# A change to a kernel

A Trainium2 kernel in raw Bass. Each change is traced through the code before it is run; then its result is given, and at the end why.

## The inputs

The reference program's inputs, by name, type and shape:

~~~text
x: float32 [8, 128, 256]
fside_S2_0: float32 [128]
ctx_2048: float32 [8, 128, 256]
mask_SxS2_bc0: bool [128, 128]
mask_BxS2_bk0: bool [8, 128]
L0_attn_Wq: float32 [256, 256]
L0_attn_Wk: float32 [256, 256]
L0_attn_Wv: float32 [256, 256]
L0_attn_Wo: float32 [256, 256]
L0_attn_bo: float32 [256]
L0_xattn_k: float32 [16, 256]
L0_ffn_shared_w1: float32 [2, 256, 176]
L0_ffn_shared_b1: float32 [2, 176]
L0_ffn_shared_w2: float32 [2, 176, 256]
L0_ffn_shared_b2: float32 [2, 256]
L0_ffn_routed_w1: float32 [16, 256, 176]
L0_ffn_routed_b1: float32 [16, 176]
L0_ffn_routed_w2: float32 [16, 176, 256]
L0_ffn_routed_b2: float32 [16, 256]
L0_ffn_centroids: float32 [16, 256]
L0_ffn_bias: float32 [16]
L1_attn_Wq: float32 [256, 256]
L1_attn_bq: float32 [256]
L1_attn_Wk: float32 [256, 256]
L1_attn_bk: float32 [256]
L1_attn_Wv: float32 [256, 256]
L1_attn_bv: float32 [256]
L1_attn_Wo: float32 [256, 256]
L1_attn_bo: float32 [256]
L1_xattn_Wq: float32 [256, 256]
L1_xattn_bq: float32 [256]
L1_xattn_Wk: float32 [64, 256]
L1_xattn_bk: float32 [64]
L1_xattn_Wv: float32 [64, 256]
L1_xattn_bv: float32 [64]
L1_xattn_Wo: float32 [256, 256]
L1_xattn_bo: float32 [256]
L1_ffn_router_w: float32 [32, 256]
L1_ffn_e_bias: float32 [32]
L1_ffn_W_gate: float32 [32, 256, 128]
L1_ffn_W_up: float32 [32, 256, 128]
L1_ffn_W_down: float32 [32, 128, 256]
L1_ffn_shared_gate: float32 [256, 256]
L1_ffn_shared_up: float32 [256, 256]
L1_ffn_shared_down: float32 [256, 256]
~~~

## The kernel

This version passes the check below. Parts that the changes do not touch are left out, as marked.

~~~python
from contextlib import ExitStack
import concourse.bass as bass
from concourse import mybir
from concourse.alu_op_type import AluOpType as ALU
ACT = mybir.ActivationFunctionType
AX = mybir.AxisListType
F32 = mybir.dt.float32
BF16 = mybir.dt.bfloat16
F16 = mybir.dt.float16
U8 = mybir.dt.uint8
U16 = mybir.dt.uint16
P = 128
B = 8
D = 256
DC = D // P
T = B * P
EPS = 1e-5
NEG = -1.0e30
FAR = -3.0e38
HF = 512
NH = T // HF
CH, CI = 16, 8
NS, NR, FF, KR = 2, 16, 176, 4
NE0 = NS + NR
F0 = NE0 * FF
NB0 = -(-F0 // P)
LAST0 = F0 - (NB0 - 1) * P
# ... lines 28 to 33 stand in the diff
SC = SLOTS // P
SCALE1 = 2.5
ESPAN = [(0, 11), (11, 22), (22, 32)]
WRING = 16
# ... lines 38 to 40 left out
def decoder_kernel(nc, A, out):
    ctx = ExitStack()
    with ctx:
        def sb(name, shape, dt=F32):
            return ctx.enter_context(nc.sbuf_tensor(name, shape, dt))
        sems = {}
        def S(name):
            if name not in sems:
                sems[name] = ctx.enter_context(nc.semaphore(name))
            return sems[name]
        X = sb("X", [P, B, D])
        xn = sb("xn", [P, B, D])
        xnT = sb("xnT", [P, DC, T])
        CT = sb("CT", [P, B, D])
        ctxT = sb("ctxT", [P, DC, T])
        wr0 = sb("wr0", [P, 2064])
        VX = sb("VX", [P, B, 64])
        WTs = [sb(f"WT{i}", [P, 4, DC, D]) for i in range(2)]
        ident = sb("ident", [P, P])
# ... lines 60 to 63 left out
        before = sb("before", [P, P], BF16)
        onesb = sb("onesb", [P, P], BF16)
        slot_iota = sb("slot_iota", [P, CAP])
# ... lines 67 to 71 left out
        ebias = small[:, 29:61]
# ... lines 73 to 81 left out
        mx = sb("mx", [P, 4, 8], BF16)
# ... lines 83 to 106 left out
        att = R2[:, 14976:14976 + 2 * D].rearrange("p (n d) -> p n d", n=2)
# ... lines 108 to 120 left out
        xnT16 = xnT[:, :, :].rearrange("p c t -> p (c t)").bitcast(F16).rearrange("p (n c t) -> p n c t", n=2, c=DC)
        W16a1 = R2[:, 12288:13824].bitcast(F16).rearrange("p (w n c d) -> p w n c d", w=3, n=2, c=DC)
        W16ax = VX[:, :, :].rearrange("p b e -> p (b e)").bitcast(F16).rearrange("p (n c d) -> p n c d", n=2, c=DC)
        W16s1 = WTs[0][:, 0:2, :, :].rearrange("p w c d -> p (w c d)").bitcast(F16).rearrange("p (w n c d) -> p w n c d", w=2, n=2, c=DC)
        cen16 = sb("cen16", [P, 2, DC, NR], F16)
        rw16 = sb("rw16", [P, 2, DC, E1], F16)
# ... lines 127 to 133 left out
        grow = wr0[:, 0:4 * HF].rearrange("p (n t) -> p n t", n=4)
# ... lines 135 to 144 left out
        Pm = R2[:, 0:B * SLOTS // 2].bitcast(F16).rearrange("p (b s) -> p b s", b=B)
        PmT = R2[:, 5120:5120 + SC * T // 2].bitcast(F16).rearrange("p (k t) -> p k t", k=SC)
        Xp = R2[:, 10240:10240 + DC * (SLOTS + 24)].rearrange("p (c s) -> p c s", c=DC)
        Yd = R2[:, 12848:12848 + SC * D].rearrange("p (k d) -> p k d", k=SC)
        Y2 = R2[:, 0:SC * D].bitcast(F16).rearrange("p (n k d) -> p n k d", n=2, k=SC)
# ... lines 150 to 171 stand in the diff
        xh3 = CT[:, 4:8, :].bitcast(F16).rearrange("p r (n d) -> p r n d", n=2)
        xh4 = R1[:, 7680:8192].bitcast(F16).rearrange("p (r n d) -> p r n d", r=2, n=2)
        def high_low(stage, b, n):
            if stage == 5:
                return xs[n][:, b, :]
# ... lines 177 to 183 stand in the diff
        t2 = pb1[:, 320:448].rearrange("p (g a) -> p g a", a=2)
# ... lines 185 to 190 stand in the diff
        gact = ctxT[:, 0, :].rearrange("p (n t) -> p n t", n=2)
        uact = ctxT[:, 1, :].rearrange("p (n t) -> p n t", n=2)
        hs = CT[:, :, :].rearrange("p b d -> p (b d)").rearrange("p (c t) -> p c t", c=DC)
# ... lines 194 to 197 left out
        PS = ctx.enter_context(nc.psum_tensor("PS", [P, 8, 512], F32))
        def bank(i, n=512, parts=P):
            return PS[0:parts, i, 0:n]
# ... lines 201 to 203 left out
        CROSS = dict(n="ax", LM=LMs, H=32, dv=8, upb=4, wt=0, sc=float(8.0 ** -0.5), qb=2, vb=3, ob=4, KS=KSx)
        ATTENTIONS = [SELF0, SELF1, CROSS]
        def past(c, event):
            total = 0
            for a in ATTENTIONS[:ATTENTIONS.index(c)]:
                units = a["upb"] * B
                total += {"qk_ps": 2 * 4, "qk_hi": 2 * 4, "qk": 2 * 4, "stacked": 16 * 12,
                          "s": units, "st": units, "pv": units, "nT": units, "t1": units, "att": units,
                          "lm": 2 * units, "mx": 2 * units, "exp": 2 * units}.get(event, B)
            return total
        FIRST = [(SELF0, 0)]
        SECOND = [(SELF1, 0), (CROSS, CROSS_FROM)]
# ... lines 216 to 220 left out
        def unit_at(run, t, lag):
            for c, start in run:
                u = t - start - lag
                if 0 <= u < units_of(c):
                    return c, u
            return None, None
        def batch_at(run, t, lag):
            c, u = unit_at(run, t, lag)
# ... lines 229 to 231 left out
        def turned_at(run, t):
            c, b = batch_at(run, t, 10)
            if run is FIRST or (c is SELF1 and b < 2):
                return c, b
            c, b = batch_at(run, t, 11)
# ... lines 237 to 242 stand in the diff
            return PS[:, 5, 256:512]
        def unit_heads(c, u):
            if c is CROSS:
# ... lines 246 to 248 left out
        def mask_of(c, b):
            return xmask[:, b, :] if c is CROSS else causal[:, :]
        def first_products(c, half):
            return (1, 0) if c["n"] == "a1" and half == 0 else (0, 1)
        def key_at(c, idx):
            return idx // 4 if c is CROSS else idx
        def turn_at(run, t, lag):
            c, u = unit_at(run, t, lag)
            if c is CROSS:
                return (c, u, past(c, "t1") + u // 2) if u % 2 else (None, None, None)
            return (c, u, past(c, "t1") + u) if c else (None, None, None)
# ... lines 260 to 268 left out
        def dense(piece):
            e, r, first, n, k = piece
# ... lines 271 to 285 left out
        UNITS = ([(blk, half) for half in range(NH) for blk in range(PLAIN)]
                 + [(blk, half) for blk in range(PLAIN, NB0 - TAIL) for half in range(NH)]
                 + [(blk, half) for half in range(NH) for blk in range(NB0 - TAIL, NB0)])
        N0 = len(UNITS)
        HALF_DONE = [max(i for i in range(N0) if UNITS[i][1] == half) for half in range(NH)]
# ... lines 291 to 294 left out
        def summed(half, t):
            return PS[:, 4 + 2 * half + t // 2, t % 2 * 256:t % 2 * 256 + 256]
        def gate_rows(i):
            blk = UNITS[i][0]
            first, last = blk * P, min(F0, (blk + 1) * P)
            return [(e, max(first, e * FF) - first, min(last, (e + 1) * FF) - first)
                    for e in range(NE0) if e * FF < last and (e + 1) * FF > first]
        def gates_loaded(n):
# ... lines 303 to 308 stand in the diff
            def load(dst, src, sem, **kw):
                sp.dma_start(dst, src, **kw).then_inc(S(sem), 16)
            for b in range(B):
                load(X[:, b, :], A["x"][:, b, :], f"x_loaded{b}")
# ... lines 313 to 317 left out
            def stack(c):
                dv = c["dv"]
                for half in range(NH):
                    ts = slice(half * HF, (half + 1) * HF)
                    for n, w in enumerate(first_products(c, half)):
                        to = (QS, c["KS"])[w]
                        for cc in range(DC):
                            sp.wait_ge(S("att_qk_hi"), past(c, "qk_hi") + 4 * half + 2 * n + cc + 1)
                            sp.wait_ge(S("att_qk"), past(c, "qk") + 4 * half + 2 * n + cc + 1)
# ... lines 327 to 329 left out
            def stack_cross(to, src, parts, rows, sem):
                for tile in range(4):
                    for term, part in enumerate(parts):
                        spread(to, 32 * tile + 8 * term, src(tile, rows)[:, part, :], 8, sem)
# ... lines 334 to 342 left out
            for half in range(NH):
                ts = slice(half * HF, (half + 1) * HF)
# ... lines 345 to 347 left out
            def gates(n):
                i = GATED[n]
                ts = slice(UNITS[i][1] * HF, (UNITS[i][1] + 1) * HF)
# ... lines 351 to 372 left out
            for q in range(4):
                ts = slice(q * 256, (q + 1) * 256)
# ... lines 375 to 404 left out
        def _(pool):
            chain = [0]
            def link(ins):
                chain[0] += 1
                ins.then_inc(S("pool_chain"), 1)
                pool.wait_ge(S("pool_chain"), chain[0])
# ... lines 411 to 513 left out
            def block_low(blk):
                m = block_rows(blk)
                pool.wait_ge(S("w16_hi"), 2 * blk + 1)
                g.tensor_tensor(w1s[blk % RINGW][:, 1, :, 0:m], W1[:, :, blk * P:blk * P + m],
                                w1s[blk % RINGW][:, 0, :, 0:m], ALU.subtract).then_inc(S("w16_lo"), 1)
                pool.wait_ge(S("w16_hi"), 2 * blk + 2)
                g.tensor_tensor(w2s[blk % RINGW][0:m, 1, :], W2[0:m, blk, :], w2s[blk % RINGW][0:m, 0, :],
                                ALU.subtract).then_inc(S("w16_lo"), 1)
# ... lines 522 to 545 left out
            attention(SECOND)
            pool.wait_ge(S("att_proj"), 3 * B)
            band(slot_of, slot_of, 0, CAP - 1, [[P, SC], [-CAP, E1]]).then_inc(S("slot_of"), 1)
            for j in range(NH * DC):
                half, ic = divmod(j, DC)
# ... lines 551 to 556 stand in the diff
            chain = [0]
            def link(ins):
                chain[0] += 1
                ins.then_inc(S("act_chain"), 1)
                act.wait_ge(S("act_chain"), chain[0])
            def xnt(stage, b):
                act.wait_ge(S("xnT_ps"), stage * B + b + 1)
                if stage >= 2:
                    s.activation(xnT16[:, :, :, b * P:(b + 1) * P],
                                 turned(stage, b).bitcast(F16).rearrange("p (n c t) -> p n c t", n=2, c=DC),
                                 ACT.Copy).then_inc(S("xnT_ready"), 1)
                    return
                s.activation(xnT[:, :, b * P:(b + 1) * P], turned(stage, b).rearrange("p (c t) -> p c t", c=DC),
                             ACT.Copy).then_inc(S("xnT_ready"), 1)
            def high_part(stage, b):
# ... lines 572 to 575 left out
                s.activation(high_low(stage, b, 0), xn[:, b, :], ACT.Copy).then_inc(S("xh_hi"), 1)
            def weights_high(sem, hi, w):
                s.activation(hi, w, ACT.Copy).then_inc(S(sem + "_hi"), 1)
            def prepare(c, stage):
                i = 0
                for half in range(NH):
# ... lines 582 to 584 left out
                    for w in first_products(c, half):
                        for cc in range(DC):
                            i += 1
                            act.wait_ge(S("att_qk_ps"), past(c, "qk_ps") + i)
# ... lines 589 to 603 left out
            def attention(run):
                for t in steps(run, 13):
# ... lines 606 to 617 left out
                    if c:
                        act.wait_ge(S("att_pv"), number(c, u) + 1)
                        if n >= 2:
                            act.wait_ge(S("att_t1"), n - 1)
                        s.activation(nT[:, n % 2, :], bank(5, 2 * P), ACT.Copy).then_inc(S("att_nT"), 1)
# ... lines 623 to 626 left out
                    if c:
                        n = past(c, "t2") + b
# ... lines 629 to 631 left out
                        s.activation(attT[:, n % 2, :, :], bank(6, 256).rearrange("p (c t) -> p c t", c=DC),
                                     ACT.Copy).then_inc(S("att_attT"), 1)
# ... lines 634 to 636 left out
                    c, u = unit_at(run, t, 2)
                    if c:
                        n = number(c, u)
                        act.wait_ge(S("att_st"), n + 1)
                        if n >= 4:
                            act.wait_ge(S("att_pv"), n - 3)
                        for k in range(2):
# ... lines 644 to 649 stand in the diff
            act.dma_start(small[:, :], A["small"]).then_inc(S("small"), 16)
            act.dma_start(bbc[:, :, :], A["rows"]).then_inc(S("rows"), 16)
            prepare(SELF0, 0)
            attention(FIRST)
            for b in range(B):
                act.wait_ge(S("ln_done"), B + b + 1)
                s.activation(ub[:, b, :], xn[:, b, :], ACT.Copy, scale=skip[:, 0:1]).then_inc(S("xn_skip"), 1)
            def up_high(blk):
# ... lines 658 to 660 left out
                s.activation(w1s[blk % RINGW][:, 0, :, 0:m], W1[:, :, blk * P:blk * P + m],
                             ACT.Copy).then_inc(S("w16_hi"), 1)
            def down_high(blk):
                m = block_rows(blk)
                s.activation(w2s[blk % RINGW][0:m, 0, :], W2[0:m, blk, :], ACT.Copy).then_inc(S("w16_hi"), 1)
# ... lines 666 to 682 left out
            s.activation(rs0, bank(2, B * NR).rearrange("p (b e) -> p b e", b=B), ACT.Sigmoid).then_inc(S("score0"), 1)
            def gates():
                for half in range(NH):
                    act.wait_ge(S("g0T_ps"), half + 1)
                    s.activation(g0T[:, half * HF:(half + 1) * HF], bank(4 + half, parts=NE0),
                                 ACT.Copy).then_inc(S("g0T"), 1)
            for blk in range(3, 6):
                block_high(blk)
            def hidden_high(i):
# ... lines 692 to 700 left out
                s.activation(hg16[0:m, i % 3, 0, :], h, ACT.Copy).then_inc(S("hg_hi"), 1)
# ... lines 702 to 721 left out
                if i == N0 - 2:
                    for b in range(4):
                        high_part(3, b)
# ... lines 725 to 739 stand in the diff
                s.activation(Xp[:, 0, e0 * CAP:e1 * CAP], bank(2 * k, (e1 - e0) * CAP), ACT.Copy).then_inc(S("Xp0"), 1)
            def dense_rows(gr):
                act.wait_ge(S("yp"), gr + 1)
# ... lines 743 to 745 left out
            def onehots(k):
                act.wait_ge(S("PmT_ps"), k + 1)
                s.activation(PmT[:, k, :], PS[:, 6 + k % 2, :].bitcast(F16), ACT.Copy).then_inc(S("PmT"), 1)
            def gate_values(gr):
# ... lines 750 to 752 left out
                s.activation(esig[:, gr % 2], bank(gr % 2).rearrange("p (a w) -> p a w", a=2)[:, :, 0:I1],
                             ACT.Silu).then_inc(S("esig"), 1)
            gate_values(0)
            onehots(0)
            for gr in range(NGR):
# ... lines 758 to 760 left out
                s.activation(ehT[:, gr % 2], bank(2 + gr % 2, 256).rearrange("p (a s) -> p a s", a=2),
                             ACT.Copy).then_inc(S("ehT"), 1)
# ... lines 763 to 776 left out
        def _(dve):
            v = nc.vector
            chain = [0]
            def link(ins):
                chain[0] += 1
                ins.then_inc(S("dve_chain"), 1)
                dve.wait_ge(S("dve_chain"), chain[0])
# ... lines 784 to 788 left out
                v.tensor_tensor(x, x, src, ALU.add).then_inc(S("x_updated"), 1)
# ... lines 790 to 839 left out
            def cross_keys():
                for half in range(NH):
                    ts = slice(half * HF, (half + 1) * HF)
# ... lines 843 to 863 left out
            def cross_queries(q, cc):
                ts = slice(q * 256, (q + 1) * 256)
# ... lines 866 to 868 left out
            def attention(run):
                for t in steps(run, 10):
                    c, u, n = turn_at(run, t, 6)
                    if c:
# ... lines 873 to 877 left out
                        if c is CROSS:
# ... lines 879 to 882 left out
                            v.tensor_tensor(to, o[:, :, 0:dv], r.unsqueeze(2).broadcast_to([P, 16, dv]),
                                            ALU.mult).then_inc(S("att_att"), 1)
                        else:
# ... lines 886 to 889 left out
                            v.tensor_tensor(to, o[:, :, :, 0:dv], r.unsqueeze(3).broadcast_to([P, 4, 2, dv]),
                                            ALU.mult).then_inc(S("att_att"), 1)
                    done, b = batch_at(run, t, 8)
                    if done:
                        stage = STAGE[done["n"]]
                        dve.wait_ge(S("att_proj"), past(done, "proj") + b + 1)
# ... lines 896 to 900 left out
                    c, u = unit_at(run, t, 0)
                    if c:
                        n = number(c, u)
                        if c is not CROSS:
# ... lines 905 to 908 left out
                        for k in range(2):
                            v.tensor_reduce(mx[:, n % 4, 4 * k:4 * k + 4], bank(k).rearrange("p (h k) -> p h k", h=4),
                                            AX.X, ALU.max).then_inc(S("att_mx"), 1)
                    if done:
                        dve.wait_ge(S("x_updated"), stage * B + b + 1)
                        variance(b)
                    c, b = batch_at(run, t, 9)
                    if c:
# ... lines 917 to 922 stand in the diff
            dve.wait_ge(S("ln_done"), 2 * B)
            def skipped(b):
                dve.wait_ge(S("skip_ps"), b + 1)
                v.tensor_tensor(wb[:, b, :], CT[:, b, :], bank(4 + b % 2, 256), ALU.mult).then_inc(S("wb_ready"), 1)
            for h in range(CH):
                for m in range(DC):
# ... lines 929 to 932 left out
                    v.tensor_tensor(z, bank(i % 4).rearrange("p (b j i) -> p b j i", b=B, j=CI),
                                    x1.unsqueeze(2).broadcast_to([P, B, CI, CI]), ALU.mult).then_inc(S("z"), 1)
                    dve.wait_ge(S("z"), i + 1)
                    v.tensor_reduce(oT[:, m, :].rearrange("p (b c) -> p b c", b=B)[:, :, h * CI:(h + 1) * CI],
                                    z, AX.X, ALU.add).then_inc(S("oT"), 1)
# ... lines 938 to 951 left out
            v.memset(sc0[:, :, NR:20], NEG).then_inc(S("pad0"), 1)
# ... lines 953 to 970 left out
            def gated(i):
                if i in GATED:
# ... lines 973 to 977 left out
                    v.tensor_tensor(hg[0:m, i % 3, :], hid[0:m, i % 4, :], grow[0:m, n % 4, :],
                                    ALU.mult).then_inc(S("hg"), 1)
            def hidden_low(i):
# ... lines 981 to 985 left out
                v.tensor_tensor(hg16[0:m, i % 3, 1, :], h, hg16[0:m, i % 3, 0, :],
                                ALU.subtract).then_inc(S("hg16"), 1)
# ... lines 988 to 1006 left out
                if late in (5, 6):
                    for b in range(2 * late - 10, 2 * late - 8):
                        normalise(3, b)
# ... lines 1010 to 1068 stand in the diff
                v.tensor_copy(Xp[:, 1, e0 * CAP:e1 * CAP], bank(2 * k + 1, (e1 - e0) * CAP)).then_inc(S("Xp1"), 1)
            dve.wait_ge(S("slot_of"), 1)
            for hb in range(2):
                dve.wait_ge(S("wslot_ps"), hb + 1)
                for k in range(5):
                    ins = v.tensor_tensor(wprod[:, k, :, :],
                                          PS[:, 6 + hb, k * 96:(k + 1) * 96].rearrange("p (s e) -> p s e", s=3),
                                          slot_of[:, 5 * hb + k, :].unsqueeze(1).broadcast_to([P, 3, E1]), ALU.mult)
                link(ins)
                v.tensor_reduce(wslot[:, 5 * hb:5 * hb + 5], wprod, AX.XY, ALU.add).then_inc(S("wslot"), 1)
# ... lines 1079 to 1084 left out
            for gr in range(NGR):
# ... lines 1086 to 1088 left out
                v.tensor_tensor(eh[:, gr % 2], esig[:, gr % 2],
                                bank(gr % 2).rearrange("p (a w) -> p a w", a=2)[:, :, I1:2 * I1], ALU.mult).then_inc(S("eh"), 1)
# ... lines 1091 to 1093 left out
            for k in range(SC):
                dve.wait_ge(S("y_hi"), k + 1)
                v.scalar_tensor_tensor(Y2[:, 1, k, :], Yd[:, k, :], wslot[:, k:k + 1],
                                       Y2[:, 0, k, :], ALU.mult, ALU.subtract).then_inc(S("y_lo"), 1)
# ... lines 1098 to 1101 left out
        def _(pe):
# ... lines 1103 to 1112 left out
            def xnt(stage, b):
# ... lines 1114 to 1117 left out
                if stage >= 2:
                    pe.wait_ge(S("xh_hi"), split_before(stage) + b + 1)
                    pe.wait_ge(S("xh_lo"), split_before(stage) + b + 1)
                    o_ = turned(stage, b).bitcast(F16).rearrange("p (n c t) -> p n c t", n=2, c=DC)
# ... lines 1122 to 1130 left out
            def three(o_, left, right):
                for dc in range(DC):
                    for p in PRODUCTS:
                        ins = mm(o_, left(p[0], dc), right(p[1], dc), dc == 0 and p == (0, 0), dc == DC - 1 and p == PRODUCTS[-1])
                return ins
            def prepare(c, stage):
                WT = WTs[c["wt"]]
                def queries_or_keys(half, w):
                        pe.wait_ge(S("xnT_ready"), stage * B + 4 * half + 4)
                        for cc in range(DC):
                            if half:
                                pe.wait_ge(S("att_qk"), past(c, "qk") + 4)
                            ts = slice(half * HF, (half + 1) * HF)
# ... lines 1144 to 1184 left out
            def attention(run):
                def mask(c, u):
                    upb = c["upb"]
                    b, first = divmod(u, upb)
# ... lines 1189 to 1205 left out
                def scores(c, u):
                    ts = slice(u // c["upb"] * P, (u // c["upb"] + 1) * P)
# ... lines 1208 to 1223 left out
                def scores_by_key(c, u):
                    n = number(c, u)
                    ts = slice(u // c["upb"] * P, (u // c["upb"] + 1) * P)
# ... lines 1227 to 1258 left out
                pe.wait_ge(S("att_qk"), past(c0, "qk") + 8)
                pe.wait_ge(S("const"), 5)
                products = turned_x = updates = transposed = asked = 0
                for t in steps(run, 12):
# ... lines 1263 to 1273 left out
                    if turned_x:
                        pe.wait_ge(S("xnT_ready"), turned_x)
# ... lines 1276 to 1282 left out
                    if run is SECOND:
# ... lines 1284 to 1287 left out
                    if c:
                        if c is CROSS:
                            pv(c, u - 1)
                        pv(c, u)
                        products = n + 1
                    c, u, n = turn_at(run, t, 5)
                    if c:
# ... lines 1295 to 1300 stand in the diff
                    c, b = batch_at(run, t, 6)
                    if c:
                        n = past(c, "t2") + b
                        pe.wait_ge(S("att_att"), past(c, "att") + 2 * (b + 1))
                        if updates:
                            pe.wait_ge(S("x_updated"), updates)
                        for cc in range(DC):
                            ins = tr(PS[:, 6, cc * P:(cc + 1) * P], att[:, n % 2, cc * P:(cc + 1) * P])
# ... lines 1309 to 1311 left out
                    if c:
                        pe.wait_ge(S("att_attT"), transposed)
                        if updates:
                            pe.wait_ge(S("x_updated"), updates)
                        n = past(c, "t2") + b
                        for cc in range(DC):
# ... lines 1318 to 1325 stand in the diff
            for half in range(NH):
                turn(half)
                pe.wait_ge(S("w_a0"), 16)
# ... lines 1329 to 1353 left out
            pe.wait_ge(S("xnT_ready"), 2 * B)
            for b in range(B):
                if b >= 2:
                    pe.wait_ge(S("x_updated"), B + b - 1)
# ... lines 1358 to 1361 left out
            def up(i):
                blk, half = UNITS[i]
                m = block_rows(blk)
                ts = slice(half * HF, (half + 1) * HF)
# ... lines 1366 to 1408 left out
            pe.wait_ge(S("g0T"), NH)
            pe.wait_ge(S("b_e0"), 16)
            turn, queries_or_keys, values = prepare(SELF1, 3)
            for i in range(N0):
                if 1 <= i < N0 - 3:
                    up(i + 3)
                if i == 2:
                    pe.wait_ge(S("kx_lo"), NH)
# ... lines 1417 to 1424 left out
            pe.wait_ge(S("x_updated"), 3 * B)
            values(0)
            pe.wait_ge(S("att_qk"), past(SELF1, "qk") + 2)
            turn(1)
            for w in first_products(SELF1, 1):
# ... lines 1430 to 1466 stand in the diff
                        for dc in range(DC):
                            ins = mm(bank(2 * k + dc, (e1 - e0) * CAP), xs[part][:, b, dc * P:(dc + 1) * P],
                                     Pm[:, b, e0 * CAP:e1 * CAP], b == 0 and part == 0, b == B - 1 and part == 1)
            ins.then_inc(S("gather_ps"), 1)
            pe.wait_ge(S("w3"), 1)
            for k in range(SC):
                for b in range(B):
                    ins = mm(PS[:, 6 + k // 5, k % 5 * 96:(k % 5 + 1) * 96], Pm[:, b, k * P:(k + 1) * P], w3[:, b, :],
# ... lines 1475 to 1477 left out
            def turn_onehots(k):
# ... lines 1479 to 1482 left out
                o_ = PS[:, 6 + k % 2, :].bitcast(F16)
# ... lines 1484 to 1534 left out
            for b in range(B):
                o_ = bank(b, D)
# ... lines 1537 to 1542 left out
def lay_out(a):
# ... lines 1544 to 1576 left out
    b1 = np.zeros(NB0 * P, np.float32)
# ... lines 1578 to 1592 left out
    gate, up = (a[f"L1_ffn_W_{n}"].reshape(E1, DC, P, I1).transpose(2, 0, 1, 3).reshape(P, E1, DC * I1)
# ... lines 1594 to 1624 left out
~~~

## The check

Each version is built for the chip and then run in the instruction-level simulator with its race detector on. The run must end, and the outputs must be finite and agree with the reference within bounds. A version can fail by a data race, a semaphore race, a deadlock, NaN or inf, wrong values, a read of memory that it has not written, or a refusal by the build. The simulator fills memory that was never written with NaN and refuses most reads of bytes that still belong to an earlier tile.

## Change 1, to the kernel above

~~~diff
--- before.py
+++ after.py
@@ -28,6 +28,7 @@
 E1, I1, NG1, TKG, K1 = 32, 128, 8, 3, 4
 TAIL = 7
 CROSS_FROM = 20
+EARLY = 5
 RINGW = 8
 CAP = -(-5 * T // (4 * E1))
 SLOTS = E1 * CAP
@@ -150,22 +151,19 @@
         w3 = R2[:, 15408:15408 + B * 48].bitcast(F16).rearrange("p (b e) -> p b e", b=B)
         slot_of = R2[:, 15792:15792 + SC * E1].rearrange("p (k e) -> p k e", k=SC)
         wslot = R2[:, 16112:16112 + SC]
-        rs1 = wr0[:, 0:256].rearrange("p (b e) -> p b e", b=B)
-        sb1 = wr0[:, 256:512].rearrange("p (b e) -> p b e", b=B)
-        mk1 = wr0[:, 512:512 + B * 36].rearrange("p (b e) -> p b e", b=B)
-        rp1 = wr0[:, 800:800 + B * 36].rearrange("p (b e) -> p b e", b=B)
         gt1 = wr0[:, 1088:1344].rearrange("p (b e) -> p b e", b=B)
         vl1 = wr0[:, 1344:1600].rearrange("p (b e) -> p b e", b=B)
-        gs1 = wr0[:, 1600:1600 + B * 13].rearrange("p (b e) -> p b e", b=B)
-        gp1 = wr0[:, 1704:1704 + B * 13].rearrange("p (b e) -> p b e", b=B)
-        m81 = wr0[:, 1808:1872].rearrange("p (b e) -> p b e", b=B)
-        mg1 = wr0[:, 1872:1936].rearrange("p (b e) -> p b e", b=B)
         su1 = wr0[:, 1936:1944]
         rc1 = wr0[:, 1944:1952]
         VP = sb("VP", [P, 4096])
         EV = VP[:, 0:GE * 3 * D].rearrange("p (e w) -> p e w", e=GE)
         VS = VP[:, :].rearrange("p (b h e) -> p b h e", b=B, h=16)
-        Pb = VP[:, 0:2048].rearrange("p (a h k) -> p a h k", a=2, h=8)
+        rs1 = VP[:, 0:256].rearrange("p (b e) -> p b e", b=B)
+        sb1 = VP[:, 256:512].rearrange("p (b e) -> p b e", b=B)
+        mk1 = VP[:, 512:512 + B * 36].rearrange("p (b e) -> p b e", b=B)
+        gs1 = VP[:, 800:800 + B * 13].rearrange("p (b e) -> p b e", b=B)
+        gp1 = VP[:, 904:904 + B * 13].rearrange("p (b e) -> p b e", b=B)
+        pb1 = VP[:, 1024:2048]
         PT = VP[:, 2048:4096].rearrange("p (a k) -> p a k", a=4)
         xs = [PT[:, 2 * n:2 * n + 2, :].rearrange("p a k -> p (a k)").bitcast(F16).rearrange("p (b d) -> p b d", b=B)
               for n in range(2)]
@@ -177,7 +175,6 @@
             return xh4[:, b % 2, n, :] if stage == 4 else xh3[:, b % 4, n, :]
         def split_before(stage):
             return {2: 0, 3: B, 4: 2 * B, 5: 3 * B}[stage]
-        pb1 = Pb[:, 1, :, :].rearrange("p h k -> p (h k)")
         big1 = pb1[:, 0:128].rearrange("p (g a) -> p g a", a=2)
         small1 = pb1[:, 128:256].rearrange("p (g a) -> p g a", a=2)
         t1 = pb1[:, 256:320]
@@ -185,6 +182,10 @@
         sel1 = pb1[:, 448:704].rearrange("p (b e) -> p b e", b=B)
         selb1 = pb1[:, 704:832].bitcast(BF16).rearrange("p (b e) -> p b e", b=B)
         gmask1 = pb1[:, 832:896].rearrange("p (b g) -> p b g", b=B)
+        m81 = pb1[:, 896:960].rearrange("p (b e) -> p b e", b=B)
+        mg1 = pb1[:, 960:1024].rearrange("p (b e) -> p b e", b=B)
+        rp1 = pb1[:, 0:B * 36].rearrange("p (b e) -> p b e", b=B)
+        warm = sb("warm", [P, 1])
         wtmp = vl1
         wprod = wr0[:, 0:480].rearrange("p (k s e) -> p k s e", k=5, s=3)
         E2 = [xn[:, 0:6, :].rearrange("p (e w) d -> p e (w d)", e=2), ctxT[:, :, 0:3 * D]]
@@ -237,6 +238,19 @@
             return (None, None) if c is SELF1 and b < 2 else (c, b)
         def number(c, u):
             return past(c, "s") + u
+        PARTS = [(0, EARLY), (EARLY, B)]
+        SCORED = {CROSS_FROM + 16 + 4 * b: b for b in range(EARLY)}
+        SHARED_BANKS = [(1, 2), (3, 4), (1, 2), (6, 7)]
+        LAST_UNIT = CROSS_FROM + 4 * B - 1
+        def score_place(b):
+            return PS[:, 7, 256 + b * E1:256 + (b + 1) * E1] if b < EARLY else PS[:, 0, b * E1:(b + 1) * E1]
+        def scores_of(part):
+            b0, b1 = PARTS[part]
+            first = 256 if part == 0 else b0 * E1
+            return PS[:, (7, 0)[part], first:first + (b1 - b0) * E1].rearrange("p (b e) -> p b e", e=E1)
+        def ranks_of(part):
+            b0, b1 = PARTS[part]
+            return PS[:, (5, 6)[part], 0:(b1 - b0) * E1]
         STAGE = {"a0": 0, "a1": 3, "ax": 4}
         QUERIES = {14: [(0, 0)], 15: [(0, 1)], 19: [(1, 0)], 21: [(1, 1)], 23: [(2, 0)], 25: [(2, 1)], 27: [(3, 0)], 29: [(3, 1)]}
         def query_place(q, cc):
@@ -303,6 +317,10 @@
             return 16 * sum(len(gate_rows(GATED[k])) for k in range(n % 4, n + 1, 4))
         NGR = E1 // GE
         GS = GE * CAP
+        def onehot(engine, b):
+            return engine.tensor_tensor(Pm[:, b, :].rearrange("p (e c) -> p e c", e=E1),
+                                        vl1[:, b, :].unsqueeze(2).broadcast_to([P, E1, CAP]),
+                                        slot_iota[:, :].unsqueeze(1).broadcast_to([P, E1, CAP]), ALU.is_equal)
         block = ctx.enter_context(nc.Block())
         @block.sync
         def _(sp):
@@ -551,6 +569,17 @@
                 pool.wait_ge(S("s_up"), j + 1)
                 g.tensor_tensor(hs[:, ic, half * HF:(half + 1) * HF], gact[:, j % 2, :], uact[:, j % 2, :],
                                 ALU.mult).then_inc(S("hs"), 1)
+            pool.wait_ge(S("selb1"), 2)
+            g.tensor_tensor(gt1, sel1, rs1, ALU.mult).then_inc(S("chosen"), 1)
+            pool.wait_ge(S("chosen_rec"), 1)
+            link(g.tensor_tensor(gt1, gt1, rc1.unsqueeze(2).broadcast_to([P, B, E1]), ALU.mult))
+            link(g.tensor_scalar(gt1, gt1, SCALE1, None, ALU.mult))
+            for part in range(3):
+                ins = g.tensor_copy(w3[:, :, part * E1:(part + 1) * E1], gt1)
+                if part < 2:
+                    link(ins)
+                    link(g.tensor_tensor(gt1, gt1, w3[:, :, part * E1:(part + 1) * E1], ALU.subtract))
+            ins.then_inc(S("w3"), 1)
         @block.scalar
         def _(act):
             s = nc.scalar
@@ -644,6 +673,24 @@
                             s.activation(PTm[:, n % 4, 4 * k:4 * k + 4, :],
                                          bank(2 + (2 * n + k) % 3).rearrange("p (h q) -> p h q", h=4),
                                          ACT.Exp, scale=c["sc"]).then_inc(S("att_exp"), 1)
+                    if run is SECOND and t == LAST_UNIT + 4:
+                        act.wait_ge(S("att_t1"), past(CROSS, "t1") + 2 * B - 1)
+                        router(0)
+                    if run is SECOND and t == LAST_UNIT + 8:
+                        shared(0)
+                    if run is SECOND and t == LAST_UNIT + 10:
+                        s.activation(warm[:, :], ident[:, 0:1], ACT.Sigmoid)
+            def router(part):
+                b0, b1 = PARTS[part]
+                act.wait_ge(S("score1_ps"), part + 1)
+                s.activation(rs1[:, b0:b1, :], scores_of(part), ACT.Sigmoid).then_inc(S("score1"), 1)
+            def shared(j):
+                gate, up = SHARED_BANKS[j]
+                act.wait_ge(S("s_ps"), j + 1)
+                if j >= 2:
+                    act.wait_ge(S("hs"), j - 1)
+                s.activation(gact[:, j % 2, :], bank(gate), ACT.Silu).then_inc(S("s_gate"), 1)
+                s.activation(uact[:, j % 2, :], bank(up), ACT.Copy).then_inc(S("s_up"), 1)
             act.wait_ge(S("const"), 1)
             s.activation(nT[:, 0, 0:1], ident[:, 0:1], ACT.Copy)
             act.wait_ge(S("x_loaded7"), 16)
@@ -725,15 +772,8 @@
             hidden_high(N0 - 1)
             prepare(SELF1, 3)
             attention(SECOND)
-            act.wait_ge(S("score1_ps"), 1)
-            s.activation(rs1, bank(2, B * E1).rearrange("p (b e) -> p b e", b=B), ACT.Sigmoid).then_inc(S("score1"), 1)
-            def shared(j):
-                act.wait_ge(S("s_ps"), j + 1)
-                if j >= 2:
-                    act.wait_ge(S("hs"), j - 1)
-                s.activation(gact[:, j % 2, :], bank(4 + 2 * (j % 2)), ACT.Silu).then_inc(S("s_gate"), 1)
-                s.activation(uact[:, j % 2, :], bank(5 + 2 * (j % 2)), ACT.Copy).then_inc(S("s_up"), 1)
-            for j in range(NH * DC):
+            router(1)
+            for j in range(1, NH * DC):
                 shared(j)
             act.wait_ge(S("gather_ps"), 1)
             for k, (e0, e1) in enumerate(ESPAN):
@@ -917,6 +957,72 @@
                         normalise(STAGE[c["n"]] + 1, b)
                     if run is SECOND and t in (1, 3, 5, 7):
                         cross_values(t // 2)
+                    if run is SECOND and t == LAST_UNIT + 3:
+                        v.memset(gs1[:, :, NG1:13], NEG)
+                        link(v.memset(mk1[:, :, E1:36], NEG))
+                    if run is SECOND and t == LAST_UNIT + 4:
+                        pair_scores(0)
+                    if run is SECOND and t == LAST_UNIT + 6:
+                        group_scores(0)
+                        group_choice(0)
+                    if run is SECOND and t == LAST_UNIT + 8:
+                        expert_best(0)
+                    if run is SECOND and t == LAST_UNIT + 9:
+                        expert_choice(0)
+            def pair_scores(part):
+                b0, b1 = PARTS[part]
+                bs, gs = slice(b0, b1), slice(b0 * NG1, b1 * NG1)
+                dve.wait_ge(S("score1"), part + 1)
+                link(v.tensor_tensor(sb1[:, bs, :], rs1[:, bs, :],
+                                     ebias[:, :].unsqueeze(1).broadcast_to([P, b1 - b0, E1]), ALU.add))
+                pairs = sb1.rearrange("p b e -> p (b e)").rearrange("p (g a c) -> p g a c", a=2, c=2)[:, gs]
+                v.tensor_reduce(big1[:, gs], pairs, AX.X, ALU.max)
+                link(v.tensor_reduce(small1[:, gs], pairs, AX.X, ALU.min))
+            def group_scores(part):
+                b0, b1 = PARTS[part]
+                gs = slice(b0 * NG1, b1 * NG1)
+                v.tensor_tensor(t1[:, gs], big1[:, gs, 0], big1[:, gs, 1], ALU.add)
+                link(v.tensor_tensor(t2[:, gs], big1[:, gs], small1[:, gs], ALU.add))
+                link(v.tensor_tensor(t2[:, gs, 0], t2[:, gs, 0], t2[:, gs, 1], ALU.max))
+                link(v.tensor_tensor(gs1[:, b0:b1, 0:NG1], t2[:, gs, 0].rearrange("p (b g) -> p b g", g=NG1),
+                                     t1[:, gs].rearrange("p (b g) -> p b g", g=NG1), ALU.max))
+            def group_choice(part):
+                b0, b1 = PARTS[part]
+                for b in range(b0, b1):
+                    ins = v.max(mg1[:, b, :], gs1[:, b, 0:NG1])
+                link(ins)
+                link(v.memset(mg1[:, b0:b1, TKG:8], NEG))
+                for b in range(b0, b1):
+                    ins = v.match_replace(out=gp1[:, b, :], in_to_replace=mg1[:, b, :], in_values=gs1[:, b, :],
+                                          imm_value=FAR)
+                link(ins)
+            def expert_best(part):
+                b0, b1 = PARTS[part]
+                bs = slice(b0, b1)
+                link(v.tensor_tensor(gmask1[:, bs], gp1[:, bs, 0:NG1], gs1[:, bs, 0:NG1], ALU.not_equal))
+                link(v.tensor_tensor(mk1[:, bs, 0:E1].rearrange("p b (g k) -> p b g k", g=NG1),
+                                     sb1[:, bs].rearrange("p b (g k) -> p b g k", g=NG1),
+                                     gmask1[:, bs].unsqueeze(3).broadcast_to([P, b1 - b0, NG1, E1 // NG1]), ALU.mult))
+                for b in range(b0, b1):
+                    ins = v.max(m81[:, b, :], mk1[:, b, 0:E1])
+                link(ins)
+            def expert_choice(part):
+                b0, b1 = PARTS[part]
+                bs = slice(b0, b1)
+                link(v.memset(m81[:, bs, K1:8], NEG))
+                for b in range(b0, b1):
+                    ins = v.match_replace(out=rp1[:, b, :], in_to_replace=m81[:, b, :], in_values=mk1[:, b, :],
+                                          imm_value=FAR)
+                link(ins)
+                link(v.tensor_tensor(sel1[:, bs], rp1[:, bs, 0:E1], mk1[:, bs, 0:E1], ALU.not_equal))
+                v.tensor_copy(selb1[:, bs], sel1[:, bs]).then_inc(S("selb1"), 1)
+            def slots(part):
+                b0, b1 = PARTS[part]
+                es = slice(b0 * E1, b1 * E1)
+                dve.wait_ge(S("rank_ps"), part + 1)
+                v.scalar_tensor_tensor(vl1.rearrange("p b e -> p (b e)")[:, es], sel1.rearrange("p b e -> p (b e)")[:, es],
+                                       -1000.0, ranks_of(part), ALU.mult, ALU.add).then_inc(S("vl"), 1)
+                dve.wait_ge(S("vl"), part + 1)
             prepare(SELF0)
             attention(FIRST)
             dve.wait_ge(S("ctx_loaded"), 16)
@@ -1010,59 +1116,25 @@
             hidden_low(N0 - 1)
             prepare(SELF1, half_done)
             attention(SECOND)
-            v.memset(gs1[:, :, NG1:13], NEG)
-            link(v.memset(mk1[:, :, E1:36], NEG))
-            dve.wait_ge(S("score1"), 1)
-            link(v.tensor_tensor(sb1, rs1, ebias[:, :].unsqueeze(1).broadcast_to([P, B, E1]), ALU.add))
-            pairs = sb1.rearrange("p b e -> p (b e)").rearrange("p (g a c) -> p g a c", a=2, c=2)
-            v.tensor_reduce(big1, pairs, AX.X, ALU.max)
-            link(v.tensor_reduce(small1, pairs, AX.X, ALU.min))
-            v.tensor_tensor(t1, big1[:, :, 0], big1[:, :, 1], ALU.add)
-            link(v.tensor_tensor(t2, big1, small1, ALU.add))
-            link(v.tensor_tensor(t2[:, :, 0], t2[:, :, 0], t2[:, :, 1], ALU.max))
-            link(v.tensor_tensor(gs1[:, :, 0:NG1], t2[:, :, 0].rearrange("p (b g) -> p b g", b=B),
-                                 t1.rearrange("p (b g) -> p b g", b=B), ALU.max))
-            for b in range(B):
-                ins = v.max(mg1[:, b, :], gs1[:, b, 0:NG1])
-            link(ins)
-            link(v.memset(mg1[:, :, TKG:8], NEG))
-            for b in range(B):
-                ins = v.match_replace(out=gp1[:, b, :], in_to_replace=mg1[:, b, :], in_values=gs1[:, b, :], imm_value=FAR)
-            link(ins)
-            link(v.tensor_tensor(gmask1, gp1[:, :, 0:NG1], gs1[:, :, 0:NG1], ALU.not_equal))
-            link(v.tensor_tensor(mk1[:, :, 0:E1].rearrange("p b (g k) -> p b g k", g=NG1),
-                                 sb1.rearrange("p b (g k) -> p b g k", g=NG1),
-                                 gmask1.unsqueeze(3).broadcast_to([P, B, NG1, E1 // NG1]), ALU.mult))
-            for b in range(B):
-                ins = v.max(m81[:, b, :], mk1[:, b, 0:E1])
-            link(ins)
-            link(v.memset(m81[:, :, K1:8], NEG))
-            for b in range(B):
-                ins = v.match_replace(out=rp1[:, b, :], in_to_replace=m81[:, b, :], in_values=mk1[:, b, :], imm_value=FAR)
-            link(ins)
-            link(v.tensor_tensor(sel1, rp1[:, :, 0:E1], mk1[:, :, 0:E1], ALU.not_equal))
-            v.tensor_copy(selb1, sel1).then_inc(S("selb1"), 1)
-            dve.wait_ge(S("rank_ps"), 1)
-            link(v.scalar_tensor_tensor(vl1.rearrange("p b e -> p (b e)"), sel1.rearrange("p b e -> p (b e)"), -1000.0,
-                                        bank(3, B * E1), ALU.mult, ALU.add))
+            slots(0)
             dve.wait_ge(S("att_proj"), 3 * B)
-            for b in range(B):
-                v.tensor_tensor(Pm[:, b, :].rearrange("p (e c) -> p e c", e=E1),
-                                vl1[:, b, :].unsqueeze(2).broadcast_to([P, E1, CAP]),
-                                slot_iota[:, :].unsqueeze(1).broadcast_to([P, E1, CAP]),
-                                ALU.is_equal).then_inc(S("Pm"), 1)
-            dve.wait_ge(S("Pm"), B)
-            link(v.tensor_tensor(gt1, sel1, rs1, ALU.mult))
+            onehot(v, 0).then_inc(S("Pm"), 1)
+            onehot(v, 1).then_inc(S("Pm"), 1)
+            pair_scores(1)
+            group_scores(1)
+            onehot(v, 2).then_inc(S("Pm"), 1)
+            group_choice(1)
+            onehot(v, 3).then_inc(S("Pm"), 1)
+            expert_best(1)
+            expert_choice(1)
+            onehot(v, 4).then_inc(S("Pm"), 1)
+            dve.wait_ge(S("chosen"), 1)
             link(v.tensor_reduce(su1, gt1, AX.X, ALU.add))
             link(v.tensor_scalar(su1, su1, 1e-20, None, ALU.add))
-            link(v.reciprocal(rc1, su1))
-            link(v.tensor_tensor(gt1, gt1, rc1.unsqueeze(2).broadcast_to([P, B, E1]), ALU.mult))
-            link(v.tensor_scalar(gt1, gt1, SCALE1, None, ALU.mult))
-            for part in range(3):
-                link(v.tensor_copy(w3[:, :, part * E1:(part + 1) * E1], gt1))
-                if part < 2:
-                    link(v.tensor_tensor(gt1, gt1, w3[:, :, part * E1:(part + 1) * E1], ALU.subtract))
-            v.memset(su1, 0.0).then_inc(S("w3"), 1)
+            v.reciprocal(rc1, su1).then_inc(S("chosen_rec"), 1)
+            slots(1)
+            for b in range(EARLY, B):
+                onehot(v, b).then_inc(S("Pm"), 1)
             link(v.memset(Xp[:, :, SLOTS:SLOTS + 24], 0.0))
             dve.wait_ge(S("gather_ps"), 1)
             for k, (e0, e1) in enumerate(ESPAN):
@@ -1295,6 +1367,8 @@
                         pe.wait_ge(S("att_nT"), n + 1)
                         if n >= 1:
                             pe.wait_ge(S("att_att"), n)
+                        if run is SECOND and t in SCORED:
+                            score(SCORED[t])
                         for k in range(2):
                             ins = tr(PS[:, 7, k * P:(k + 1) * P], nT[:, n % 2, k * P:(k + 1) * P])
                         ins.then_inc(S("att_t1"), 1)
@@ -1318,8 +1392,35 @@
                             ins = mm(PS[:, 6, 256:512], attT[:, n % 2, cc, :], WTs[c["wt"]][:, 3, cc, :], cc == 0, cc == 1)
                         ins.then_inc(S("att_proj"), 1)
                         updates = STAGE[c["n"]] * B + b + 1
-                    if not any(unit_at(run, t, lag)[0] for lag in range(4)):
+                    if run is SECOND and t > LAST_UNIT + 3:
+                        if t == LAST_UNIT + 5:
+                            pe.wait_ge(S("att_mx"), past(CROSS, "mx") + 2 * 4 * B)
+                            score(EARLY)
+                            shared_up(0, 0)
+                        if t == LAST_UNIT + 7:
+                            pe.wait_ge(S("att_exp"), past(CROSS, "exp") + 2 * 4 * B)
+                            shared_up(0, 1)
+                            shared_up(1, 0)
+                        if t == LAST_UNIT + 9:
+                            score(EARLY + 1)
+                            shared_up(1, 1)
+                    elif not any(unit_at(run, t, lag)[0] for lag in range(4)):
                         keep_busy(3, 4)
+            def score(b):
+                pe.wait_ge(S("xnT_ready"), 5 * B + b + 1)
+                pe.wait_ge(S("w16r_lo"), 2)
+                ins = three(score_place(b), lambda n, dc: xnT16[:, n, dc, b * P:(b + 1) * P],
+                            lambda n, dc: rw16[:, n, dc, :])
+                if b + 1 in (EARLY, B):
+                    ins.then_inc(S("score1_ps"), 1)
+            def shared_up(j, w):
+                half, ic = divmod(j, DC)
+                ts = slice(half * HF, (half + 1) * HF)
+                pe.wait_ge(S("w16s1_lo"), w + 1)
+                ins = three(bank(SHARED_BANKS[j][w]), lambda n, dc: W16s1[:, w, n, dc, ic * P:(ic + 1) * P],
+                            lambda n, dc: xnT16[:, n, dc, ts])
+                if w == 1:
+                    ins.then_inc(S("s_ps"), 1)
             pe.wait_ge(S("const"), 1)
             keep_busy(32)
             turn, queries_or_keys, values = prepare(SELF0, 0)
@@ -1430,37 +1531,33 @@
                 queries_or_keys(1, w)
             values(1)
             attention(SECOND)
-            pe.wait_ge(S("xnT_ready"), 6 * B)
-            pe.wait_ge(S("w16r_lo"), 2)
-            for b in range(B):
-                ins = three(PS[:, 2, b * E1:(b + 1) * E1], lambda n, dc: xnT16[:, n, dc, b * P:(b + 1) * P],
-                            lambda n, dc: rw16[:, n, dc, :])
-            ins.then_inc(S("score1_ps"), 1)
-            def ranks():
-                pe.wait_ge(S("selb1"), 1)
+            def ranks(part):
+                pe.wait_ge(S("selb1"), part + 1)
                 pe.wait_ge(S("const"), 8)
-                for b in range(B):
-                    o_ = PS[:, 3, b * E1:(b + 1) * E1]
+                b0, b1 = PARTS[part]
+                for b in range(b0, b1):
+                    o_ = ranks_of(part)[:, (b - b0) * E1:(b - b0 + 1) * E1]
                     for b2 in range(b):
                         mm(o_, onesb[:, :], selb1[:, b2, :], b2 == 0, False)
                     ins = mm(o_, before[:, :], selb1[:, b, :], b == 0, True)
                 ins.then_inc(S("rank_ps"), 1)
             WT = WTs[1]
             pe.wait_ge(S("w_s1"), 16)
-            for j in range(NH * DC):
-                half, ic = divmod(j, DC)
-                ts = slice(half * HF, (half + 1) * HF)
-                if j >= 2:
-                    pe.wait_ge(S("s_up"), j - 1)
-                for w in range(2):
-                    if (j, w) == (NH * DC - 1, 1):
-                        ranks()
-                    pe.wait_ge(S("w16s1_lo"), w + 1)
-                    ins = three(bank(4 + 2 * (j % 2) + w), lambda n, dc: W16s1[:, w, n, dc, ic * P:(ic + 1) * P],
-                                lambda n, dc: xnT16[:, n, dc, ts])
-                ins.then_inc(S("s_ps"), 1)
-            pe.wait_ge(S("s_up"), NH * DC)
+            score(B - 1)
+            pe.wait_ge(S("s_up"), 1)
+            shared_up(2, 0)
+            ranks(0)
+            shared_up(2, 1)
+            pe.wait_ge(S("x_updated"), 5 * B)
+            pe.wait_ge(S("att_att"), past(CROSS, "att") + 2 * B)
+            shared_up(3, 0)
+            shared_up(3, 1)
+            pe.wait_ge(S("score1"), 2)
+            pe.wait_ge(S("s_up"), 3)
             for b in range(B):
+                if b == EARLY - 1:
+                    pe.wait_ge(S("s_up"), 4)
+                    ranks(1)
                 pe.wait_ge(S("Pm"), b + 1)
                 for part in range(2):
                     for k, (e0, e1) in enumerate(ESPAN):
~~~

### Trace

1. Hunks in order.
- Constants: `EARLY = 5`.
- Views: `rs1`, `sb1`, `mk1`, `gs1`, `gp1` move from `wr0` to VP 0:1008. `pb1` is VP 1024:2048, `m81` and `mg1` go inside it, and `rp1` aliases `pb1` 0:288. `warm` is new.
- Helpers: `PARTS`, `SCORED`, `SHARED_BANKS`, `score_place` (bank 7 from 256, or bank 0), `ranks_of` (banks 5, 6), `onehot`.
- Pool: the gate values and `w3` move here, with semaphores `chosen` and `chosen_rec`.
- ACT: `router(0)`, `shared(0)` and `warm` inside `attention(SECOND)`; `router(1)` and `shared(1..3)` after it.
- DVE: the router is cut into functions over two parts, with `slots` on `vl`.
- PE: `score` and `shared_up` inside attention; then the tail with `ranks(0)`, `ranks(1)` and the gather.

2. Step numbers. `LAST_UNIT` = 20+32-1 = 51. `SCORED` = {36:0, 40:1, 44:2, 48:3, 52:4}. At lag 5 these are CROSS units 11, 15, 19, 23, 27, all odd, so `turn_at` returns CROSS and every score is issued. DVE's last trigger is t=60, lag 9 of unit 51, which its normalise block also needs. No trigger is lost.

3. Do the scores wait for xnT that comes too late? Batch b is normalised by DVE at t = 20+4b+3+9 = 32+4b and turned by PE at lag 11, t = 34+4b. PE scores it at 36+4b. For b=4 these are 48, 50, 52. `score(5)` at t=56 follows the turn at 54, `score(6)` at 60 follows 58, and `score(7)` comes after the loop. Each wait is on something PE issued earlier, so PE does not block itself.

4. Bank 7 while scores accumulate. The turn writes `PS[:, 7, k * P:...]`, columns 0:256; scores take 256:416. Before `score`, PE waits `att_att >= n`, so DVE has read the previous turn. PE writes stay in issue order. A later `first_mm` clears bits and not data, and each score group is complete by then. The score data survive.

5. Who else is on bank 7 when ACT reads the scores? `router(0)` runs at ACT t=55 after `att_t1 >= past(CROSS,"t1") + 2*B - 1` = 32+15 = 47, and after `score1_ps >= 1`. CROSS turns have n = 32..47. The count 47 means n=46 (unit 29, PE t=54) is written. The turn n=47 (unit 31, PE t=56) is still to come.

6. What holds turn n=47 behind ACT's sigmoid? PE waits `att_nT >= 48` and `att_att >= 47`. The second is DVE's read of n=46 at the top of DVE t=55 (lag 6), before `pair_scores(0)` waits on `score1`, so it does not follow the sigmoid. The first comes from ACT's nT copy. The lag of that copy is in a left-out line. At lag 4, between the busy test over lags 0 to 3 and PE's turn at 5, unit 31 is copied at ACT t=55 in a block ahead of `router(0)`. Then PE's write of bank 7 columns 0:256 is unordered with ACT's read of 256:416. At lag 5 the copy follows the router on ACT's FIFO and closes this.

7. DVE against ACT on the same bank. `att_t1 >= 47` releases both DVE's read of turn 46 and ACT's sigmoid. Nothing printed makes ACT wait for `att_att >= 47`. The Trainium skill's PSUM page counts two engines on one bank and quadrant as a collision, reads with reads included, whatever the columns. This pair is open on either lag. Whether the detector reports read with read is not printed.

8. Other banks.
- Bank 0, `score(5)`: after `att_mx` of all units. Bank 1 likewise.
- Banks 2, 3, 4: after `att_exp` of all units.
- `shared_up(2, .)`: banks 1, 2 after `s_up >= 1`.
- `shared_up(3, .)`: banks 6, 7 after `x_updated >= 40` and all `att_att`; router(0)'s read precedes `s_up` 1 on ACT.
- `ranks(0)` in bank 5: after xnT_ready 48, waited in `score(7)`.
- Gather: bank 0 after `score1 >= 2`, banks 1 to 4 after `s_up >= 3`, bank 5 after `Pm >= 1`, which follows `slots(0)`.
- `ranks(1)` in bank 6: after `s_up >= 4`.
These close.

9. Deadlock in the tail? DVE waits `chosen`; Pool waits `hs` work, then `selb1 >= 2`. `hs` needs `s_up` 4, hence `s_ps` 4, and PE issues all of `shared_up` before waiting `Pm`. `selb1` 2 is issued on DVE before its wait on `chosen`. ACT's `router(1)` needs `score(7)`, issued before `shared_up(2,0)`. In the loop, `shared(0)` at ACT t=59 needs PE t=58. Of Pm, `ranks(1)` at b=4 needs 4 only. No cycle.

10. Aliases in `pb1`. Part 0 of `rp1` is 0:180. Part 1 then writes `big1` 80:128 and `small1` 208:256, after `sel1` part 0 has consumed `rp1` and been linked. Part 1 of `rp1` is 180:288 and covers parts of `small1` and `t1`, already read. `m81` 896:960 and `mg1` 960:1024 are disjoint from `gmask1` 832:896. Pads 8:13 and 32:36 are set at t=54 under a link.

11. VP against other users. `VS` for SELF1 was last read around t=20, long before t=54. `PT` and `xs` are 2048:4096. `EV` overlaps VP 0:3072, and its load wait is in left-out lines. The old code read `sel1` columns inside it until just before `w3`, so at least that part had to wait about that long. Columns 0:768 had no router user before; their wait cannot be seen.

12. Pool operands are all SBUF: `sel1`, `rs1`, `rc1`, `gt1`, `w3`. `chosen_rec` orders DVE's sum before `gt1` is overwritten, and links order the rest. `w3` is incremented on the last copy. In VP `slots(1)` reads only `sel1` of b 5..7, VP 1632 up.

13. Weighing. Arithmetic, aliases and waits hold except on bank 7: `router(0)` stops one turn short of the last. It is certainly unordered with DVE's read of turn 46, and likely with PE's write of turn 47. That would be a PSUM bank conflict, so the forecast is a data race, held with moderate confidence because the nT lag is unseen.

Verdict before the run: it fails with a data race (chance of passing: 46 in 100).

### Result

The version failed with a data race.

~~~text
PsumBankConflict: PSUM bank conflict (core 0): Activation READ(PS) and the earlier DVE READ(PS) both use PSUM bank 7, partitions 0-31, and nothing orders them: the earlier instruction is DVE instruction #642 and engine Activation is only synchronized with DVE instructions through #639.
Prior Instruction I-4046 : DVE Reciprocal wait:S[att_t2]>=22 out=[dt.float32@rec_set:[[32, 128], [1, 16]]] in=[dt.float32@PS_set+3592:[[4096, 128], [16, 16]]]  update:S[dve_chain]++1
[cut]
~~~

## Trying a fix

Step 7 found this: DVE #642, a Reciprocal of bank 7, against the ACT read in `router(0)`; ACT is synchronized with DVE only through #639. The message is cut. A repair needs ACT to await `att_att` 47; step 6's likely PE write needs `score1` before turn 47.

~~~diff
--- before.py
+++ after.py
@@ -675,5 +675,5 @@
                                          ACT.Exp, scale=c["sc"]).then_inc(S("att_exp"), 1)
                     if run is SECOND and t == LAST_UNIT + 4:
-                        act.wait_ge(S("att_t1"), past(CROSS, "t1") + 2 * B - 1)
+                        act.wait_ge(S("att_att"), past(CROSS, "att") + 2 * B - 1)
                         router(0)
                     if run is SECOND and t == LAST_UNIT + 8:
@@ -1368,4 +1368,6 @@
                         if n >= 1:
                             pe.wait_ge(S("att_att"), n)
+                        if run is SECOND and t == LAST_UNIT + 5:
+                            pe.wait_ge(S("score1"), 1)
                         if run is SECOND and t in SCORED:
                             score(SCORED[t])
~~~

`att_att` 47 follows DVE's reads of turn 46, and DVE issues them before `pair_scores(0)`. PE then holds turn 47 at t=56 until the sigmoid is done. `router(0)` needs only PE work up to t=54, so no cycle appears in printed lines. The new risk is an ACT wait in a left-out line on later PE work. A second fault, such as the unseen `EV` load wait, may also have been hidden. Chance of passing: 72 in 100.

The patched version passed the check.

The run confirms the patched version passes the check; it was not run on a chip. The `att_att` wait cures the reported pair. The sigmoid and the write of turn 47 must be ordered, because both use bank 7. Whether that takes a `score1` wait on PE rests on the left-out lag of the `nT` copy: at lag 5 the copy already orders them. That wait was not tested alone, so "needs `score1` before turn 47" is not shown as the need of an added wait. The `EV` wait stays unseen.

## Why change 1 failed

The rule comes from the Trainium skill's PSUM page: two engines may not use one bank and quadrant unordered, reads with reads and disjoint columns included. A count raised when a turn is written releases its reader; it does not show that the reader has finished. Here `att_t1` 47 lets ACT read the scores in bank 7 while DVE may still be reading turn 46 there.

Before the change ACT read the scores with `bank(2, B * E1)`, after the attention loop and away from the turned columns of bank 7 that DVE reads.

A chip could be harmed as well, if the two reads overlap in time: the PSUM page measured ScalarE-read against VectorE-read on one bank and quadrant as `PSUM_COLLISION`, with mostly wrong data for the readers. This kernel on a chip: not run.

The trace in hindsight. The forecast was right. Step 7 decided it, with the right engines, bank and missing `att_att` wait. The message settles its doubt: read with read is reported.

Step 13's "stops one turn short of the last" is true of the count, but it is not the defect: the wait in the patched version also stops at 47, on DVE's count. The "unit 51" of step 2 is a step number: the unit at step 51 is CROSS unit 31, and the trigger at t=60 is as stated.

Step 6's PE write of turn 47 hung on an unseen lag. The message does not name it, and the patched version orders it with a wait of its own, so the run does not tell whether ACT's `nT` copy already did. Step 11's `EV` and `VS` timings were guesses.

To carry over. When a result is placed in unused columns of a PSUM bank that other engines still use, check that its reader is ordered, before or after, against every other engine's reads and writes of that bank in the same quadrants. A wait on the matmul engine's write count does not order it after the other reader's read of that write.
